# A change to a kernel

A Trainium2 kernel in raw Bass. Each change is traced through the code before it is run; then its result is given, and at the end why.

## The inputs

From the reference program:

~~~python
kernel_name = 'mk_seq_postln_d1_jaxref_r4_920df3'
_drawn_inputs = setup_inputs
def setup_inputs(seed: int=0):
    np.random.seed(seed)
    _w = jnp.asarray
    def _L0_attn_setup():
        import jax, jax.numpy as jnp
        import numpy as np
        B, T, C, H = (2, 512, 256, 16)
        HS = C // H
        def _rope_cos_sin(t, hs):
            pos = jnp.arange(t, dtype=jnp.float32)[:, None]
            i = jnp.arange(1, hs // 2 + 1, dtype=jnp.float32)[None]
            theta = 1.0 / 10000.0 ** (2.0 * (i - 1.0) / hs)
            ang = pos * theta
            return (jnp.cos(ang), jnp.sin(ang))
        def _apply_rope(u, cos, sin):
            u2 = u.reshape(*u.shape[:-1], HS // 2, 2)
            x0, x1 = (u2[..., 0], u2[..., 1])
            c = cos[None, None]
            s = sin[None, None]
            r0 = x0 * c - x1 * s
            r1 = x0 * s + x1 * c
            return jnp.stack([r0, r1], axis=-1).reshape(u.shape)
        key = jax.random.key(seed)
        ks = jax.random.split(key, 5)
        return {'x': jax.random.normal(ks[0], (B, T, C), dtype=jnp.float32), 'W_qkv': jax.random.normal(ks[1], (C, 3 * C), dtype=jnp.float32) * 0.02, 'b_qkv': jax.random.normal(ks[2], (3 * C,), dtype=jnp.float32) * 0.02, 'W_proj': jax.random.normal(ks[3], (C, C), dtype=jnp.float32) * 0.02, 'b_proj': jax.random.normal(ks[4], (C,), dtype=jnp.float32) * 0.02}
    _L0_attn_in = _L0_attn_setup()
    def _L0_ffn_setup():
        import jax, jax.numpy as jnp
        import numpy as np
        B, S, D = (4, 512, 256)
        E = 8
        DFF = 1024
        CAP_FACTOR = 1.25
        key = jax.random.key(seed)
        ks = jax.random.split(key, 4)
        std_gate = float(np.sqrt(0.1 / D))
        inputs = jax.random.normal(ks[0], (B, S, D), dtype=jnp.float32)
        gate_w = jax.random.normal(ks[1], (E, D), dtype=jnp.float32) * std_gate
        w1 = jax.random.normal(ks[2], (E, D, DFF), dtype=jnp.float32) * (1.0 / np.sqrt(D))
        b1 = jnp.zeros((E, DFF), dtype=jnp.float32)
        w2 = jax.random.normal(ks[3], (E, DFF, D), dtype=jnp.float32) * (1.0 / np.sqrt(DFF))
        b2 = jnp.zeros((E, D), dtype=jnp.float32)
        return {'inputs': inputs, 'gate_w': gate_w, 'w1': w1, 'b1': b1, 'w2': w2, 'b2': b2}
    _L0_ffn_in = _L0_ffn_setup()
    _d = {'L0_attn_x': _L0_attn_in['x'], 'L0_attn_W_qkv': _L0_attn_in['W_qkv'], 'L0_attn_b_qkv': _L0_attn_in['b_qkv'], 'L0_attn_W_proj': _L0_attn_in['W_proj'], 'L0_attn_b_proj': _L0_attn_in['b_proj'], 'L0_ffn_gate_w': _L0_ffn_in['gate_w'], 'L0_ffn_w1': _L0_ffn_in['w1'], 'L0_ffn_b1': _L0_ffn_in['b1'], 'L0_ffn_w2': _L0_ffn_in['w2'], 'L0_ffn_b2': _L0_ffn_in['b2']}
    _x0 = _d['L0_attn_x']
    _d['L0_attn_x'] = jax.random.normal(jax.random.fold_in(jax.random.key(seed), 1), (2, 2048, 256), dtype=_x0.dtype)
    del _x0
    return _d
def setup_inputs(seed=0):
    import zlib
    import numpy as np
    out = dict(_drawn_inputs(seed))
    spreads = {'L0_ffn_b1': (0.0, 0.569), 'L0_ffn_b2': (0.0, 0.406)}
    factors = {'L0_attn_W_qkv': 6.14, 'L0_attn_b_qkv': 4.281, 'L0_attn_W_proj': 3.342}
    for name, (base, spread) in spreads.items():
        noise = np.random.default_rng([zlib.crc32(name.encode()), seed]).standard_normal(out[name].shape)
        drawn = base * np.exp(spread * noise) if base else spread * noise
        out[name] = jnp.asarray(drawn.astype(out[name].dtype))
    for name, factor in factors.items():
        out[name] = (out[name] * factor).astype(out[name].dtype)
    return out
~~~

## The kernel

This version passes the check below. Parts that the changes do not touch are left out, as marked.

~~~python
import math
from contextlib import ExitStack
import numpy as np
import concourse.bass as bass
from concourse import mybir
F32 = mybir.dt.float32
BF16 = mybir.dt.bfloat16
F32R = mybir.dt.float32r
U32 = mybir.dt.uint32
ALU = mybir.AluOpType
ACT = mybir.ActivationFunctionType
AX = mybir.AxisListType
P = 128
B, T, C, H = 2, 2048, 256, 16
HS = C // H
KT = C // P
E, DFF = 8, 1024
CAP = math.ceil(1.25 * B * T / E)
CHUNK = 512
NCH = T // CHUNK
TPC = CHUNK // P
QKG = 2 * C // P
SCALE = 1.0 / math.sqrt(HS)
EPS = 1e-5
TERMS = [(0, 0), (0, 1), (1, 0), (1, 1), (0, 2), (2, 0)]
NTERM = len(TERMS)
SROWS = NTERM * HS
NPIECE = 3
KROWS = SROWS + NPIECE
HPU = 4
NG = H // HPU
UNITS = B * NG
VW = HS + 1
OW = P // HPU
# ... lines 35 to 44 left out
CG = C + E
# ... lines 46 to 48 left out
def max_items():
    items, fold_after, turn_at = [], {}, {}
    for at, c in enumerate(ORDER):
# ... lines 52 to 59 left out
        before = ORDER[at - 1]
# ... lines 61 to 65 left out
ITEMS, FOLD_AFTER, TURN_AT = max_items()
# ... lines 67 to 69 left out
LEAD = TURN_AT[NCH - 1] + 10
def max_plan():
# ... lines 72 to 74 left out
    plan, m, seen, done = [], LEAD, 0, 0.0
    for w in width:
        seen += w
        start = m
        while m < LEAD + NRING and done + cost[m % NRING] <= seen / sum(width) * sum(cost) + 1e-6:
# ... lines 80 to 82 left out
    assert m == LEAD + NRING
    return plan
PLAN = max_plan()
class GateTensors:
    def __init__(self, nc, kept, logit_x, gate_c):
        def sb(name, shape, dt=F32):
            return kept.enter_context(nc.sbuf_tensor(name, shape, dt, side="right"))
        self.wproj_s = sb("wproj_s", [P, KT, CG])
# ... lines 91 to 94 left out
        self.logit_x, self.gate_c = logit_x, gate_c
# ... lines 96 to 105 left out
                          (self.bproj_s, "bproj"), (self.bprojT_s, "bprojT"), (self.before_s, "before"), (self.ones_s, "ones16"),
                          (self.prefer_s, "prefer"), (self.slot_base_s, "slot_base"), (self.token_s, "tok0"))
def project_and_attend(nc, x, wqk, wv, bqk, rope_cos, rope_sin, ident, store_d, load_d, causal, o_d, no_rows,
                       slots_d, kept, gate_srcs, gate_sems):
    with ExitStack() as ctx:
        def sb(name, shape, dt=F32, own=ctx):
            return own.enter_context(nc.sbuf_tensor(name, shape, dt))
        def ps(name, shape, dt=F32, own=ctx):
            return own.enter_context(nc.psum_tensor(name, shape, dt))
        def sem(name):
            return ctx.enter_context(nc.semaphore(name))
        logit_x = kept.enter_context(nc.sbuf_tensor("logit_x", [P, B * NCH, TPC, E], F32, side="right"))
        gate_c = kept.enter_context(nc.sbuf_tensor("gate_centred", [P, KT, E], F32, side="right"))
        id_s = sb("p1_id", [P, P])
        mask_s = sb("mask_s", [P, CHUNK])
        v_s = sb("v_s", [P, B, NQT, H, VW])
        q_stack = [sb("q_stack0", [P, NCH, HPU, CHUNK], BF16)]
        k_stack = [sb("k_stack0", [P, NCH, HPU, CHUNK], BF16)]
        part_max = sb("part_max", [P, NQT, HPU, NCH])
        row_max = [sb(f"row_max{c}", [P, NMAXROW]) for c in range(NCH)]
        max_neg = [sb(f"max_neg{c}", [NMAXROW, P]) for c in range(NCH)]
# ... lines 127 to 140 stand in the diff
            hi = [sb(f"hi{i}", [P, QKG, CHUNK], BF16, own=early) for i in range(2)]
            rest_s = [sb(f"rest_s{i}", [P, QKG, CHUNK], own=early) for i in range(2)]
            mid = [sb(f"mid{i}", [P, QKG, CHUNK], BF16, own=early) for i in range(2)]
            low = [sb(f"low{i}", [P, QKG, CHUNK], BF16, own=early) for i in range(2)]
            psP = ps("psP", [P, QKG, CHUNK], own=early)
            psT = ps("psT", [P, KT, CHUNK], own=early)
            psV = ps("psV", [P, 2, CHUNK], own=early)
        scratch = sb("scratch", [P, HPU, CHUNK])
        q_stack.append(sb("q_stack1", [P, NCH, HPU, CHUNK], BF16))
        k_stack.append(sb("k_stack1", [P, NCH, HPU, CHUNK], BF16))
        probs = [sb(f"probs{i}", [P, HPU, CHUNK]) for i in range(NPROB)]
        o_s = [sb(f"o_s{i}", [P, CHUNK]) for i in range(2)]
        held = GateTensors(nc, kept, logit_x, gate_c)
        scores = [ps(f"scores{p}", [P, 2, CHUNK]) for p in range(2)]
        ring = [ps(f"ring{i}", [P, CHUNK]) for i in range(3)]
        out_p = ps("out_p", [P, CHUNK])
        id_loaded = sem("id_loaded")
        mask_loaded = sem("mask_loaded")
        first_loaded = sem("first_unit_loaded")
        first_queries_loaded = [sem(f"first_queries{c}_loaded") for c in range(NCH - 1)]
        v_ones_set = sem("v_ones_set")
# ... lines 162 to 169 left out
        x_turned = sem("x_turned")
        xT_ready = sem("xT_ready")
        qk_projected = sem("qk_projected")
        v_projected = sem("v_projected")
        multiplied = sem("multiplied")
        roped = sem("roped")
# ... lines 176 to 178 left out
        low_ready = sem("low_ready")
        v_ready = sem("v_ready")
        pieces_stored = [sem(f"pieces_stored{i}") for i in range(2)]
        CHUNKS = B * NCH
        PIECE_DMAS = 16 * NPIECE * QKG
        ones_set = sem("ones_row_set")
# ... lines 185 to 193 left out
        ring_full = sem("ring_full")
        ring_read = sem("ring_read")
# ... lines 196 to 205 left out
        def _(sp):
            def load_x(n):
                if n >= 2:
                    sp.wait_ge(x_turned, n - 1)
                sp.dma_start(xin[n % 2][:], x[n // NCH, n % NCH]).then_inc(x_loaded[n % 2], 16)
            def store_piece(n, piece, g):
                k, ready, tile = ((0, hi_ready, hi), (1, mid_ready, mid), (2, low_ready, low))[piece]
                cols = slice(n % NCH * CHUNK, (n % NCH + 1) * CHUNK)
                sp.wait_ge(ready, QKG * n + g + 1)
                sp.dma_start(store_d[n // NCH, k, g // 2, g % 2, :, :, cols],
                             tile[n % 2][:, g, :]).then_inc(pieces_stored[n % 2], 16)
            def load_first_keys(row_groups):
                for r in row_groups:
                    sp.dma_start(k_stack[0][r * HS:(r + 1) * HS], load_d[0, TERMS[r][1], 1, 0].rearrange(
                        "d j (c t) -> d c j t", t=CHUNK)).then_inc(first_loaded, 16)
            def load_first_queries(c, loaded):
                for r in range(NTERM):
                    sp.dma_start(q_stack[0][r * HS:(r + 1) * HS, c],
# ... lines 224 to 231 left out
            sp.dma_start(wqk_s[:], wqk).then_inc(wqk_loaded, 16)
            sp.dma_start(bqk_s[:], bqk).then_inc(wqk_loaded, 16)
            sp.dma_start(gate_s[:], gate_srcs["gate"]).then_inc(gate_loaded, 16)
            for part, cols in enumerate((slice(0, CHUNK), slice(CHUNK, T))):
                sp.dma_start(cos_s[:, cols], rope_cos[:, cols]).then_inc(rope_loaded[part], 16)
                sp.dma_start(sin_s[:, cols], rope_sin[:, cols]).then_inc(rope_loaded[part], 16)
                if part == 0:
                    sp.dma_start(wv_s[:, :, 0:C], wv).then_inc(wv_loaded, 16)
                    load_x(1)
            sp.dma_start(mask_s[:], causal).then_inc(mask_loaded, 16)
            for n in range(CHUNKS):
                if n + 2 < CHUNKS:
# ... lines 244 to 261 left out
            def load_chunk(b, g, i, c):
                cols = slice(c * CHUNK, (c + 1) * CHUNK)
                for r, (qp, kp) in enumerate(TERMS):
                    rows = slice(r * HS, (r + 1) * HS)
                    for stack, side, piece in ((q_stack, 0, qp), (k_stack, 1, kp)):
                        sp.dma_start(stack[i][rows, c],
                                     load_d[b, piece, side, g, :, :, cols]).then_inc(stack_loaded[i][c], 16)
            def load_max(c, i, uses):
                sp.wait_ge(max_cut[c], N_CUT * uses)
                for pc in range(NPIECE):
                    sp.dma_start(q_stack[i][SROWS + pc:SROWS + pc + 1, c], max_rows[c][pc][:]).then_inc(max_loaded[c], 16)
# ... lines 273 to 294 left out
            def unit(u, b, g, i, last, two_ahead):
                if last:
# ... lines 297 to 305 left out
                if last:
# ... lines 307 to 310 left out
                if not last:
# ... lines 312 to 319 left out
            sp.wait_ge(x_turned, CHUNKS)
            sp.wait_ge(v_projected, 2 * CHUNKS)
            sp.wait_ge(multiplied, 8 * CHUNKS)
            sp.wait_ge(roped, QKG * CHUNKS)
            sp.wait_ge(low_ready, QKG * CHUNKS)
            for i in range(2):
                sp.wait_ge(pieces_stored[i], PIECE_DMAS * CHUNKS // 2)
            for c in ORDER:
                load_chunk(0, 1, 1, c)
            half = NG // 2
            for k in range(0, half):
                for i in range(2):
                    u = 2 * k + i
                    unit(u, 0, u, i, False, (k, 2 - 2 * k + i))
            for k in range(0, half - 1):
                for i in range(2):
                    unit(2 * k + NG + i, 1, 2 * k + i, i, False, (1, 2 * k + 2 + i))
            unit(UNITS - 2, B - 1, NG - 2, 0, False, None)
            unit(UNITS - 1, B - 1, NG - 1, 1, True, None)
            sp.wait_ge(slots_filled, 16 * UNITS)
            for i in range(2):
                sp.wait_ge(o_stored[i], 1 + 16 * UNITS * NCH // 2)
        @block.tensor
        def _(pe):
            def turn(n):
                pe.wait_ge(x_loaded[n % 2], 16 * (n // 2 + 1))
                if n:
                    pe.wait_ge(xT_ready, KT * n)
                for kt in range(KT):
                    for t in range(TPC):
                        last = nc.tensor.transpose(psT[:, kt, t * P:(t + 1) * P],
                                                   xin[n % 2][:, t, kt * P:(kt + 1) * P], id_s[:])
                last.then_inc(x_turned, 1)
            def project_side(n, side):
                for g in (2 * side, 2 * side + 1):
# ... lines 355 to 363 stand in the diff
                    pe.wait_ge(gate_centred, 2)
                else:
# ... lines 366 to 372 stand in the diff
            turn(0)
            pe.wait_ge(wqk_loaded, 32)
            for n in range(CHUNKS):
                pe.wait_ge(xT_ready, KT * (n + 1))
                project_side(n, 0)
                if n == 0:
                    pe.wait_ge(gate_loaded, 16)
                    pe.wait_ge(mean_set, 1)
                    for kt in range(KT):
# ... lines 382 to 395 stand in the diff
                    pe.wait_ge(multiplied, 8 * CHUNKS)
                pe.wait_ge(exp_done[p], NSTEP * u + n)
                for hh in range(2):
                    j = 2 * p + hh
                    last = nc.tensor.matmul(scores[p][:, hh, off:CHUNK],
                                            k_stack[i][0:KROWS, kb // TPC, j, kb % TPC * P:(kb % TPC + 1) * P],
                                            q_stack[i][0:KROWS, c, j, off:CHUNK],
                                            start=True, stop=True)
                last.then_inc(scores_ready[p], 1)
            def pv_step(u, i, n):
                c, kb, off = STEPS[n]
                b, g = u // NG, u % NG
                for p in range(2):
                    pe.wait_ge(exp_done[p], NSTEP * u + n + 1)
                if n in DIAG:
                    pe.wait_ge(masked, len(DIAG) * u + DIAG.index(n) + 1)
                if u == 0 and n == 0:
                    pe.wait_ge(v_ready, 4 * CHUNKS)
                    pe.wait_ge(out_cleared, 1)
                if kb == 0:
                    pe.wait_ge(o_copied, 1 + NCH * u + NCH - 1 - c)
                for j in range(HPU):
                    last = nc.tensor.matmul(out_p[j * OW:j * OW + VW, off:CHUNK],
                                            v_s[:, b, kb, g * HPU + j, :], probs[n % NPROB][:, j, off:CHUNK],
                                            start=(kb == 0), stop=(n == LAST[c]))
                last.then_inc(pv_done, 1)
            def max_item(u, i, m, uses):
                qt, t, j, heads, w, diag = ITEMS[m]
                if m == 0 or (qt >= TPC * (NCH - 1) and t < NCH - 1 and (qt, j) == (TPC * (NCH - 1), 0)):
                    if u == 0:
                        pe.wait_ge(first_loaded, 16 * N_LOAD)
                    else:
                        pe.wait_ge(stack_loaded[i][t], 16 * N_LOAD * (uses - 1 + i))
# ... lines 429 to 435 stand in the diff
                for h in range(heads):
                    last = nc.tensor.matmul(slot[:, h * w:(h + 1) * w],
                                            q_stack[i][0:SROWS, qt // TPC, j + h, qt % TPC * P:(qt % TPC + 1) * P],
                                            k_stack[i][0:SROWS, t, j + h, 0:w], start=True, stop=True)
                last.then_inc(ring_full, 1)
            def turn_maxima(c, u, m):
                pe.wait_ge(folded[c], u + 1)
                pe.wait_ge(ring_read, NRING * u + m - 2)
                nc.tensor.transpose(ring[m % 3][0:NMAXROW, 0:P], row_max[c][:], id_s[:]).then_inc(ring_full, 1)
            def maxima(u, i, uses, first, stop):
                for m in range(first, stop):
                    if isinstance(ITEMS[m], int):
                        turn_maxima(ITEMS[m], u, m)
                    else:
                        max_item(u, i, m, uses)
            def items(u, i, uses, first, stop, ahead):
                maxima(u, i, uses[0], min(first, NRING), min(stop, NRING))
                if stop <= NRING:
                    return
                if ahead:
                    maxima(u + 1, 1 - i, uses[1], max(first, NRING) - NRING, max(stop, NRING) - NRING)
                elif first <= NRING:
                    turn_maxima(0, u + 1, 0)
            def chunk_waits(u, n):
                c, kb, _ = STEPS[n]
                if kb == 0:
                    pe.wait_ge(max_loaded[c], MAX_PRIMED[c] + MAX_DMAS * (u + 1))
            def step(u, i, uses, n, ahead, behind):
                first, stop = PLAN[n]
                second, third = min(first + 1, stop), min(first + 3, stop)
                chunk_waits(u, n)
                score_pair(u, i, n, 0)
                items(u, i, uses, first, second, ahead)
                score_pair(u, i, n, 1)
                items(u, i, uses, second, third, ahead)
                if behind:
                    pv_step(*behind)
                items(u, i, uses, third, stop, ahead)
            def unit(u, i, uses, ahead):
                for n in range(LAG, NSTEP):
                    step(u, i, uses, n, ahead, (u, i, n - LAG))
                for n in range(NSTEP - LAG, NSTEP):
                    if ahead:
# ... lines 479 to 485 stand in the diff
            for k in range(0, UNITS // 2 - 1):
                unit(2 * k, 0, (k + 1, k + 1), True)
                unit(2 * k + 1, 1, (k + 1, k + 2), True)
            unit(UNITS - 2, 0, (UNITS // 2, UNITS // 2), True)
            unit(UNITS - 1, 1, (UNITS // 2,), False)
        @block.scalar
# ... lines 492 to 501 stand in the diff
                act.wait_ge(roped, QKG * n + g + 1)
                nc.scalar.activation(hi[n % 2][:, g, :], roped_s[n % 2][:, g, :], ACT.Copy).then_inc(hi_ready, 1)
            def cut_mid(n, g):
                act.wait_ge(rest_ready, QKG * n + g + 1)
                nc.scalar.activation(mid[n % 2][:, g, :], rest_s[n % 2][:, g, :], ACT.Copy).then_inc(mid_ready, 1)
# ... lines 507 to 521 stand in the diff
                for g in (0, 1):
                    cut_hi(n, g)
# ... lines 524 to 530 stand in the diff
                    copy_v(n, 1)
                for g in (0, 1):
# ... lines 533 to 538 stand in the diff
                    act.wait_ge(scores_ready[p], NSTEP * u + n + 1)
                    if p == 0:
                        act.wait_ge(pv_done, NSTEP * u + n + 1)
                    nc.scalar.activation(probs[n % NPROB][:, 2 * p:2 * p + 2, off:CHUNK], scores[p][:, :, off:CHUNK],
                                         ACT.Exp, scale=SCALE).then_inc(exp_done[p], 1)
            def copy_o(u, c):
                act.wait_ge(pv_done, NPROB + NSTEP * u + LAST[c] + 1)
                act.wait_ge(o_stored[c % 2], 1 + 16 * (2 * u + (NCH - 1 - c) // 2))
                nc.scalar.activation(o_s[c % 2][:], out_p[:], ACT.Copy).then_inc(o_copied, 1)
            def unit(u, follows):
                for n in range(NSTEP):
                    exp_step(u, n)
                    if n == LAG - 1 and follows:
                        copy_o(u - 1, 0)
                    for c in ORDER:
                        if n - LAG == LAST[c]:
                            copy_o(u, c)
            act.wait_ge(rest_ready, QKG * CHUNKS)
            act.wait_ge(pieces_stored[0], PIECE_DMAS * CHUNKS // 2)
            unit(0, False)
            for u in range(1, UNITS):
                unit(u, True)
            copy_o(UNITS - 1, 0)
        @block.vector
        def _(dve):
            def multiply(n, side):
                at, cols = 8 * n + 4 * side, slice(n % NCH * CHUNK, (n % NCH + 1) * CHUNK)
                dve.wait_ge(rope_loaded[min(n % NCH, 1)], 32)
                for half in range(2):
                    g = 2 * side + half
                    dve.wait_ge(qk_projected, QKG * n + g + 1)
                    if at >= 8:
                        dve.wait_ge(roped, (at - 8) // 2 + 2)
                    for table, to in ((cos_s, 3 * half), (sin_s, 2 - half)):
                        nc.vector.scalar_tensor_tensor(prod[side][:, to, :], psP[:, g, :], bqk_s[:, g:g + 1],
                                                       table[:, cols], ALU.add, ALU.mult).then_inc(multiplied, 1)
            def combine(n, side):
                at = 8 * n + 4 * side
                if n >= 2:
                    dve.wait_ge(rest_ready, QKG * (n - 2) + 2 * side + 2)
                    dve.wait_ge(hi_ready, QKG * (n - 2) + 2 * side + 2)
                dve.wait_ge(multiplied, at + 4)
                for half, op in ((0, ALU.subtract), (1, ALU.add)):
                    nc.vector.tensor_tensor(roped_s[n % 2][:, 2 * side + half, :], prod[side][:, 2 * half, :],
                                            prod[side][:, 2 * half + 1, :], op).then_inc(roped, 1)
            def rest(n, side):
                for g in (2 * side, 2 * side + 1):
                    if n >= 2:
                        dve.wait_ge(low_ready, QKG * (n - 2) + g + 1)
                    dve.wait_ge(hi_ready, QKG * n + g + 1)
                    dve.wait_ge(roped, QKG * n + g + 1)
                    nc.vector.tensor_tensor(rest_s[n % 2][:, g, :], roped_s[n % 2][:, g, :], hi[n % 2][:, g, :],
                                            ALU.subtract).then_inc(rest_ready, 1)
            nc.vector.memset(mean_s[:], 1.0 / C).then_inc(mean_set, 1)
            nc.vector.memset(v_s[:, :, :, :, HS:VW].rearrange("p b t h w -> p (b t) (h w)"), 1.0).then_inc(v_ones_set, 1)
            nc.vector.memset(row_max[0][:], 0.0).then_inc(folded[0], 1)
            dve.wait_ge(v_ones_set, 1)
            dve.wait_ge(wqk_loaded, 32)
            for n in range(CHUNKS):
                multiply(n, 0)
                if n == 0:
                    dve.wait_ge(gate_means, 1)
                    centre = psV[:, 0, 0:E].unsqueeze(1).to_broadcast([P, KT, E])
                    nc.vector.tensor_tensor(wv_s[:, :, C:CG], gate_s[:], centre, ALU.subtract).then_inc(gate_centred, 1)
                    nc.vector.tensor_tensor(gate_c[:], gate_s[:], centre, ALU.subtract).then_inc(gate_centred, 1)
                if n:
                    rest(n - 1, 1)
                combine(n, 0)
                multiply(n, 1)
# ... lines 608 to 614 stand in the diff
            dve.wait_ge(mask_loaded, 16)
            def read_max(u, m):
                qt, t, j, heads, w, diag = ITEMS[m]
                if heads > 1:
                    first = scratch[:, j, 0:heads * w].rearrange("p (h w) -> p h w", h=heads)
                    pairs = 2 * NCH * u + 2 * (NCH - 1 - t) + j // 2
                    dve.wait_ge(pair_read, 1 + pairs)
                    dve.wait_ge(ring_full, NRING * u + m + 1)
                    nc.vector.tensor_tensor(first, ring[m % 3][:, 0:heads * w].rearrange("p (h w) -> p h w", h=heads),
                                            mask_s[:, CHUNK - P:CHUNK].unsqueeze(1).to_broadcast([P, heads, P]),
                                            ALU.add).then_inc(ring_read, 1)
                    dve.wait_ge(ring_read, NRING * u + m + 1)
                    nc.vector.tensor_reduce(part_max[:, qt, j:j + heads, t], first, axis=AX.X,
                                            op=ALU.max).then_inc(pair_read, 1)
                elif diag:
                    full = in_register(dve, NRING * u + m + 1)
                    read = in_register(dve, NRING * u + m - 3) if m > 3 else None
                    dve.wait_ge(ring_full, full)
                    if m > 3:
                        dve.wait_ge(ring_read, read)
                    nc.vector.tensor_tensor_reduce(out=scratch[:, j, 0:w], in0=ring[m % 3][:, 0:w],
                                                   in1=mask_s[:, CHUNK - w:CHUNK], scale=1.0, scalar=LOWEST,
# ... lines 637 to 652 left out
                nc.vector.tensor_scalar(max_neg[c][:], ring[m % 3][0:NMAXROW, 0:P], -1.0, None,
                                        ALU.mult).then_inc(ring_read, 1)
            for u in range(0, UNITS):
                for m, item in enumerate(ITEMS):
                    if isinstance(item, int):
                        negate_maxima(item, u, m)
                    else:
                        read_max(u, m)
                    if m in FOLD_AFTER:
                        fold(u, FOLD_AFTER[m], m)
            negate_maxima(0, UNITS, 0)
            dve.wait_ge(gate_sems[3], 16 * NCH)
            nc.vector.reciprocal(held.den[0][:], held.den[0][:]).then_inc(gate_sems[4], 1)
        @block.gpsimd
        def _(pool):
            nc.gpsimd.memset(k_stack[0][SROWS:KROWS], 1.0).then_inc(ones_set, 1)
            pool.wait_ge(ones_set, 1)
            for n in range(CHUNKS):
                if n >= 2:
                    pool.wait_ge(pieces_stored[n % 2], PIECE_DMAS * (n // 2))
                for g in range(QKG):
# ... lines 674 to 686 stand in the diff
                pool.wait_ge(ring_read, NRING * u + m + 1)
                nc.gpsimd.tensor_copy(first, max_neg[c][:]).then_inc(max_cut[c], 1)
                pool.wait_ge(max_cut[c], N_CUT * u + 1)
                nc.gpsimd.tensor_tensor(max_rest[:], max_neg[c][:], first, ALU.subtract).then_inc(max_cut[c], 1)
                pool.wait_ge(max_cut[c], N_CUT * u + 2)
                nc.gpsimd.tensor_copy(second, max_rest[:]).then_inc(max_cut[c], 1)
                pool.wait_ge(max_cut[c], N_CUT * u + 3)
                nc.gpsimd.tensor_tensor(third, max_rest[:], second, ALU.subtract).then_inc(max_cut[c], 1)
            def mask(u, n):
                off = STEPS[n][2]
                for p in range(2):
                    pool.wait_ge(exp_done[p], NSTEP * u + n + 1)
                block_ = probs[n % NPROB][:, :, off:off + P]
                nc.gpsimd.affine_select(out=block_, in_=block_, compare_op=ALU.is_ge, fill=0.0, base=0,
                                        pattern=[[0, HPU], [1, P]], channel_multiplier=-1).then_inc(masked, 1)
# ... lines 702 to 707 stand in the diff
                        mask(u, n)
                    for m in range(first, stop):
                        v, k = u + m // NRING, m % NRING
                        if isinstance(ITEMS[k], int) and (v < UNITS or k == TURN_AT[0]):
                            cut_maxima(ITEMS[k], v, k if v < UNITS else 0)
        return held
RW = C + 4
PROB, TOKEN = C, C + 1
NOWHERE = 1.0e6
NROWS = 3
TILES = B * T // P
NBLK = CAP // P
FT = DFF // P
assert CAP == NBLK * P
def project_and_gate(nc, gate_srcs, held, gate_sems, ident, slots_d, out_d, w_whole, w_first):
    with ExitStack() as ctx:
        def sb(name, shape, dt=F32):
            return ctx.enter_context(nc.sbuf_tensor(name, shape, dt))
        def ps(name, shape, dt=F32):
            return ctx.enter_context(nc.psum_tensor(name, shape, dt))
        def sem(name):
            return ctx.enter_context(nc.semaphore(name))
# ... lines 730 to 733 left out
        logit_x, gate_c = held.logit_x, held.gate_c
# ... lines 735 to 739 left out
        bias_rows = sb("bias_rows", [P, CG], BF16)
# ... lines 741 to 858 left out
        def _(pe):
            pe.wait_ge(all_primed, 1)
            pe.wait_ge(w_loaded, 16 * N_CONST)
            for k in range(KT):
                for c in range(KT):
                    last = nc.tensor.matmul(gate_y[:, k, :], wprojT_s[:, c, k, :], gate_c[:, c, :],
                                            start=(c == 0), stop=(c == KT - 1))
            last.then_inc(gate_projected, 1)
            pe.wait_ge(gate_y_ready, 1)
            nc.tensor.matmul(psD[:, 0:CG], bv_s[:, 0, :], wproj_s[:, 0, :], start=True, stop=False)
            for c in range(KT):
                nc.tensor.matmul(psD[:, C:CG], bprojT_s[:, c, :], gate_c[:, c, :], start=False, stop=False)
            nc.tensor.matmul(psD[:, 0:CG], bv_s[:, 1, :], wproj_s[:, 1, :], start=False,
                             stop=True).then_inc(v_bias_projected, 1)
            def project(n, tiles):
# ... lines 874 to 877 left out
                for t in tiles:
                    if n:
                        nc.tensor.matmul(psC[:, t, 0:CG], ones_s[0:BIAS_AT[-1] + 1, :], bias_rows[0:BIAS_AT[-1] + 1, :],
                                         start=True, stop=False)
                    for kt in range(KT):
                        last = nc.tensor.matmul(psC[:, t, 0:CG], yT[n % 2][:, kt, t * P:(t + 1) * P], wproj_s[:, kt, :],
                                                start=(n == 0 and kt == 0), stop=(n > 0 and kt == KT - 1))
                    if n:
                        last.then_inc(projected, 1)
            def first_bias():
                pe.wait_ge(set_up, 3 + NROWS)
                pe.wait_ge(bias_cut, 5)
                for t in range(TPC):
                    nc.tensor.matmul(psC[:, t, 0:CG], ones_s[0:BIAS_AT[-1] + 1, :], bias_rows[0:BIAS_AT[-1] + 1, :],
                                     start=False, stop=True).then_inc(projected, 1)
            def rank_chunk(n):
# ... lines 894 to 900 left out
                for t in range(TPC):
                    last = nc.tensor.matmul(counts, ones_s[:], onehot[:, t, :], start=(t == 0), stop=(t == TPC - 1))
                last.then_inc(ranks_ready, 1)
# ... lines 904 to 912 left out
        def _(act):
# ... lines 914 to 917 left out
            nc.scalar.activation(wproj_s[:, :, C:CG], gate_y, ACT.Copy).then_inc(gate_y_ready, 1)
            act.wait_ge(bias_ready, 1)
            nc.scalar.activation(bias_hi[:], bias_s[:], ACT.Copy).then_inc(bias_cut, 1)
            first, second, third = (slice(at, at + 1) for at in BIAS_AT)
            nc.scalar.activation(bias_rows[first, 0:C], bias_s[first, :], ACT.Copy).then_inc(bias_cut, 1)
            act.wait_ge(bias_rest, 1)
            nc.scalar.activation(bias_mid[:], bias_r1[:], ACT.Copy).then_inc(bias_cut, 1)
            nc.scalar.activation(bias_rows[second, 0:C], bias_r1[second, :], ACT.Copy).then_inc(bias_cut, 1)
            act.wait_ge(bias_rest, 2)
            nc.scalar.activation(bias_rows[third, 0:C], bias_r2[third, :], ACT.Copy).then_inc(bias_cut, 1)
# ... lines 928 to 936 left out
            def tokens(n):
                act.wait_ge(rows_ready, TPC * n + 1)
                nc.scalar.activation(rows[n % NROWS][:, :, TOKEN], token_s[:], ACT.Copy,
                                     bias=float(CHUNK * n)).then_inc(tokens_ready, 1)
            def plain_rows(n, i):
# ... lines 942 to 944 left out
                for t in range(TPC):
                    nc.scalar.activation(plain[i][:, t, :], rows[n % NROWS][:, t, 0:C], ACT.Copy,
# ... lines 947 to 954 left out
        def _(dve):
# ... lines 956 to 973 left out
            def cut_bias():
                dve.wait_ge(v_bias_projected, 1)
                nc.vector.tensor_tensor(bias_s[:], psD[:, 0:C], bproj_s[:], ALU.add).then_inc(bias_ready, 1)
                nc.vector.tensor_tensor(logit_x[:].rearrange("p n t e -> p (n t) e"), logit_x[:].rearrange("p n t e -> p (n t) e"),
                                        psD[:, C:CG].unsqueeze(1).to_broadcast([P, NC3 * TPC, E]),
# ... lines 979 to 1001 left out
            def choose(n):
# ... lines 1003 to 1005 left out
                nc.vector.tensor_tensor(raw[:], psC[:, :, C:CG], logit_x[:, n], ALU.add).then_inc(raw_ready, 1)
# ... lines 1007 to 1088 left out
def experts(nc, slots_d, w_whole, w1, b1, w2, b2, ident, out_d):
    with ExitStack() as ctx:
        def sb(name, shape, dt=F32):
            return ctx.enter_context(nc.sbuf_tensor(name, shape, dt))
        def ps(name, shape, dt=F32):
            return ctx.enter_context(nc.psum_tensor(name, shape, dt))
        def sem(name):
            return ctx.enter_context(nc.semaphore(name))
# ... lines 1097 to 1121 left out
        PAIRS = [(blk, kt) for blk in range(NBLK) for kt in range(KT)]
# ... lines 1123 to 1180 left out
        def _(pe):
            def turn(e, i, uses, groups):
                if groups[0] == 0:
                    pe.wait_ge(xe_loaded[i], 48 * uses)
                for s in groups:
# ... lines 1186 to 1188 left out
                    for at, (blk, kt) in enumerate(group):
                        last = nc.tensor.transpose(psX[s % 2][:, at * P:(at + 1) * P],
                                                   xe[i][:, blk, kt * P:(kt + 1) * P], id_s[:])
                    last.then_inc(turned, 1)
            def up(e, i):
                pe.wait_ge(w_lo_ready, NCUT * e + NCUT // 2)
                pe.wait_ge(x_lo_ready, NT * (e + 1))
                for ft in range(FT):
# ... lines 1197 to 1199 left out
                    for part, (b0, b1_) in enumerate(PARTS):
                        out = psH[2 * (ft % 2) + part][:, 0:(b1_ - b0) * P]
                        for kt in range(KT):
                            hi, lo = (x[i][:].rearrange("p (b k) q -> p b k q", k=KT)[:, b0:b1_, kt, :]
                                      for x in (x_hi, x_lo))
                            nc.tensor.matmul(out, w_hi[i][0][:, kt, cols], hi, start=(kt == 0), stop=False)
                            nc.tensor.matmul(out, w_hi[i][0][:, kt, cols], lo, start=False, stop=False)
                            last = nc.tensor.matmul(out, w_lo[i][0][:, kt, cols], hi,
                                                    start=False, stop=(kt == KT - 1))
                        last.then_inc(up_done, 1)
            def down(e, i, uses_next):
                pe.wait_ge(w_lo_ready, NCUT * (e + 1))
                for blk in range(NBLK):
# ... lines 1213 to 1218 left out
                    for ft in range(FT):
# ... lines 1220 to 1223 left out
                        last = nc.tensor.matmul(out, h_lo[:, ft, slots], w_hi[i][1][:, ft, :],
                                                start=False, stop=(ft == FT - 1))
                    last.then_inc(y_done, 1)
# ... lines 1227 to 1238 left out
        def _(act):
            def take_turn(e, i, groups):
                for s in groups:
                    group = TURNS[s]
                    act.wait_ge(turned, NT * e + s + 1)
                    nc.scalar.activation(x_hi[i][:, 4 * s:4 * s + len(group), :].rearrange("p a q -> p (a q)"),
                                         psX[s % 2][:, 0:len(group) * P], ACT.Copy).then_inc(x_hi_ready, 1)
# ... lines 1246 to 1254 left out
            def cut_weights(e, i, piece):
# ... lines 1256 to 1258 left out
                nc.scalar.activation(w_hi[i][m][:, part, :], w_whole[m][:, part, :],
                                     ACT.Copy).then_inc(w_hi_ready, 1)
# ... lines 1261 to 1283 left out
        def _(dve):
# ... lines 1285 to 1325 left out
            def finish(e, i, uses, last=False):
# ... lines 1327 to 1329 left out
                for blk in range(NBLK):
# ... lines 1331 to 1333 left out
                    if blk and not last:
                        cut_rows(e + 1, 1 - i, TURNS_AFTER.get(blk - 1, ()))
                    if blk in UP_CUTS and not last:
# ... lines 1337 to 1349 left out
            finish(E - 1, 1, E // 2, last=True)
# ... lines 1351 to 1376 left out
def constants():
# ... lines 1378 to 1380 left out
    theta = (1.0 / np.float32(10000.0) ** (2.0 * (row % (HS // 2)).astype(np.float32) / HS)).astype(np.float32)
# ... lines 1382 to 1399 left out
def program(nc, a, out, scratch):
# ... lines 1401 to 1405 left out
    gate_srcs = {"y": heads[:, :, 0:HS, :].rearrange("n h (d k) q -> n h d (k q)", k=KT), "x": x3,
                 "den": [parts[n, :, HS] for n in range(B * NCH)],
# ... lines 1408 to 1413 left out
    with ExitStack() as kept:
        gate_sems = (kept.enter_context(nc.semaphore("w3_loaded")),
                     [kept.enter_context(nc.semaphore(f"loaded{i}")) for i in range(2)],
                     [kept.enter_context(nc.semaphore(f"x_in{i}")) for i in range(2)],
                     kept.enter_context(nc.semaphore("den_loaded")),
                     kept.enter_context(nc.semaphore("den_inverted")),
                     kept.enter_context(nc.semaphore("rden_stored")))
# ... lines 1421 to 1427 left out
        w_whole = (kept.enter_context(nc.sbuf_tensor("w1_whole", [P, KT, DFF], F32)),
                   kept.enter_context(nc.sbuf_tensor("w2_whole", [P, FT, C], F32)))
# ... lines 1430 to 1433 left out
def kernel(L0_attn_x, L0_attn_W_qkv, L0_attn_b_qkv, L0_attn_W_proj, L0_attn_b_proj, L0_ffn_gate_w,
# ... lines 1435 to 1437 left out
    w = np.asarray(L0_attn_W_qkv).reshape(C, H, 3, HS)
    bias = np.asarray(L0_attn_b_qkv).reshape(H, 3, HS)
    arrays = {
        "x": np.asarray(L0_attn_x),
        "wqk": w[:, :, 0:2].reshape(C, H, 2, HS // 2, 2).transpose(0, 2, 4, 1, 3).reshape(C, 2 * C),
        "wv": w[:, :, 2].reshape(C, C),
        "bqk": bias[:, 0:2].reshape(H, 2, HS // 2, 2).transpose(1, 3, 0, 2).reshape(QKG, P).T,
# ... lines 1445 to 1460 left out
    scratch = [nc.dram_tensor(n, s, dt, kind="Internal").ap() for n, s, dt in (
        ("pieces_d", [B, NPIECE, 2 * C, T], BF16),
        ("o_d", [B * NCH, NG, P, CHUNK], F32), ("rd_d", [B * NCH, H, CHUNK], F32), ("slots_d", [E * CAP, RW], F32))]
    program(nc, a, out, scratch)
    return run_bass_kernel_spmd(nc, [arrays], core_ids=[0]).results[0]["out"]
~~~

## The check

Each version is built for the chip and then run in the instruction-level simulator with its race detector on. The run must end, and the outputs must be finite and agree with the reference within bounds. A version can fail by a data race, a semaphore race, a deadlock, NaN or inf, wrong values, a read of memory that it has not written, or a refusal by the build. The simulator fills memory that was never written with NaN and refuses most reads of bytes that still belong to an earlier tile. The race detector takes semaphore waits and drains, with what follows from them, as order. Queue order serves between TensorE's matmuls and transposes, except in the row-tile case below; on another engine it does not order a compute instruction's write after an earlier compute instruction's read, whatever the distance. It also counts as data races, when nothing orders them, two engines on one PSUM bank and 32-partition quadrant, reads included; two matmuls from different row tiles of one tiling mode into one bank and quadrant; and two Pool instructions in which different Q7 cores both read or both write the same 16 partitions, the cores being counted from each operand's start partition. A wait on an engine's compute instruction covers its earlier compute instructions. Most reads of SBUF or PSUM bytes last written under another tensor's name are refused, padding included.

## Change 1, to the kernel above

~~~diff
--- before.py
+++ after.py
@@ -127,14 +127,14 @@
         max_rest = sb("max_rest", [NMAXROW, P])
         max_rows = [[sb(f"max_rows{c}_{piece}", [NMAXROW, P], BF16) for piece in range(NPIECE)] for c in range(NCH)]
         bqk_s = sb("bqk_s", [P, QKG])
+        wv_s = sb("wv_s", [P, KT, CG])
         with ExitStack() as early:
             wqk_s = sb("wqk_s", [P, KT, 2 * C], own=early)
-            wv_s = sb("wv_s", [P, KT, CG], own=early)
             gate_s = sb("gate_s", [P, KT, E], own=early)
             mean_s = sb("mean_s", [P, P], own=early)
             cos_s = sb("cos_s", [P, T], own=early)
             sin_s = sb("sin_s", [P, T], own=early)
-            xT = [sb(f"xT{i}", [P, KT, CHUNK], own=early) for i in range(2)]
+            xT = [sb(f"xT{i}", [P, KT, CHUNK], own=early) for i in range(NCH)]
             xin = [sb(f"xin{i}", [P, TPC, C], own=early) for i in range(2)]
             prod = [sb(f"prod{i}", [P, 4, CHUNK], own=early) for i in range(2)]
             roped_s = [sb(f"roped_s{i}", [P, QKG, CHUNK], own=early) for i in range(2)]
@@ -355,9 +355,21 @@
                     if n:
                         pe.wait_ge(multiplied, 8 * (n - 1) + 4 * side + 2 * (g % 2 + 1))
                     for kt in range(KT):
-                        last = nc.tensor.matmul(psP[:, g, :], wqk_s[:, kt, g * P:(g + 1) * P], xT[n % 2][:, kt, :],
+                        last = nc.tensor.matmul(psP[:, g, :], wqk_s[:, kt, g * P:(g + 1) * P], xT[n % NCH][:, kt, :],
                                                 start=(kt == 0), stop=(kt == KT - 1))
                     last.then_inc(qk_projected, 1)
+            def project_late_v(q, t):
+                n = NCH + q // 2
+                if q == 0:
+                    pe.wait_ge(multiplied, 8 * CHUNKS)
+                elif q >= 2:
+                    pe.wait_ge(v_ready, 4 * NCH + 2 * (q - 1))
+                for kt in range(KT):
+                    at = (2 * (q % 2) + t) * P
+                    last = nc.tensor.matmul(scores[q % 2][:, t, 0:CG], xT[n % NCH][:, kt, at:at + P], wv_s[:, kt, :],
+                                            start=(kt == 0), stop=(kt == KT - 1))
+                if t:
+                    last.then_inc(v_projected, 1)
             def project_v(n, half):
                 if n == 0 and half == 0:
                     pe.wait_ge(wv_loaded, 16)
@@ -366,7 +378,7 @@
                     pe.wait_ge(v_ready, 2 * (2 * n + half))
                 for t in (2 * half, 2 * half + 1):
                     for kt in range(KT):
-                        last = nc.tensor.matmul(psV[:, t % 2, 0:CG], xT[n % 2][:, kt, t * P:(t + 1) * P], wv_s[:, kt, :],
+                        last = nc.tensor.matmul(psV[:, t % 2, 0:CG], xT[n % NCH][:, kt, t * P:(t + 1) * P], wv_s[:, kt, :],
                                                 start=(kt == 0), stop=(kt == KT - 1))
                 last.then_inc(v_projected, 1)
             pe.wait_ge(id_loaded, 16)
@@ -382,14 +394,15 @@
                         last = nc.tensor.matmul(psV[:, 0, 0:E], mean_s[:], gate_s[:, kt, :],
                                                 start=(kt == 0), stop=(kt == KT - 1))
                     last.then_inc(gate_means, 1)
-                else:
+                elif n < NCH:
                     project_v(n, 0)
                 if n + 1 < CHUNKS:
                     turn(n + 1)
                 project_side(n, 1)
                 if n == 0:
                     project_v(n, 0)
-                project_v(n, 1)
+                if n < NCH:
+                    project_v(n, 1)
             def score_pair(u, i, n, p):
                 c, kb, off = STEPS[n]
                 if u == 0 and n == 0:
@@ -429,7 +442,7 @@
                 if u == 0 and t == qt // TPC < NCH - 1 and (qt % TPC, j) == (0, 0):
                     pe.wait_ge(first_queries_loaded[t], 16 * NTERM)
                 if u == 0 and m == 2:
-                    pe.wait_ge(v_ready, 4 * CHUNKS)
+                    pe.wait_ge(v_ready, 4 * NCH)
                 if u or m >= 3:
                     pe.wait_ge(ring_read, NRING * u + m - 2)
                 slot = ring[m % 3][:, 0:heads * w]
@@ -479,7 +492,11 @@
                         step(u + 1, 1 - i, uses[1:], n + LAG - NSTEP, ahead, (u, i, n))
                     else:
                         pv_step(u, i, n)
-            maxima(0, 0, 1, 0, LEAD)
+            for tile in range(2 * CHUNKS):
+                maxima(0, 0, 1, 4 * tile, 4 * tile + 4)
+                project_late_v(tile // 2, tile % 2)
+            maxima(0, 0, 1, 8 * CHUNKS, LEAD)
+            pe.wait_ge(v_ready, 4 * CHUNKS)
             pe.wait_ge(ones_set, 1)
             for n in range(LAG):
                 step(0, 0, (1,), n, True, None)
@@ -492,10 +509,10 @@
         def _(act):
             def turned(n):
                 act.wait_ge(x_turned, n + 1)
-                if n >= 2:
-                    act.wait_ge(v_projected, 2 * (n - 1))
+                if n >= NCH:
+                    act.wait_ge(v_projected, 2 * (n - NCH + 1))
                 for kt in range(KT):
-                    nc.scalar.activation(xT[n % 2][:, kt, :], psT[:, kt, :], ACT.Copy).then_inc(xT_ready, 1)
+                    nc.scalar.activation(xT[n % NCH][:, kt, :], psT[:, kt, :], ACT.Copy).then_inc(xT_ready, 1)
             def cut_hi(n, g):
                 if n >= 2 and g == 0:
                     act.wait_ge(pieces_stored[n % 2], PIECE_DMAS * (n // 2))
@@ -507,15 +524,16 @@
             def copy_v(n, half):
                 act.wait_ge(v_projected, 2 * n + half + 1)
                 first = n % NCH * TPC + 2 * half
+                bank = psV if n < NCH else scores[half]
                 nc.scalar.activation(v_s[:, n // NCH, first:first + 2, :, 0:HS],
-                                     psV[:, :, 0:C].rearrange("p t (h d) -> p t h d", d=HS),
+                                     bank[:, :, 0:C].rearrange("p t (h d) -> p t h d", d=HS),
                                      ACT.Copy).then_inc(v_ready, 1)
-                nc.scalar.activation(logit_x[:, n, 2 * half:2 * half + 2, :], psV[:, :, C:CG],
+                nc.scalar.activation(logit_x[:, n, 2 * half:2 * half + 2, :], bank[:, :, C:CG],
                                      ACT.Copy).then_inc(v_ready, 1)
             turned(0)
             act.wait_ge(v_ones_set, 1)
             for n in range(CHUNKS):
-                if n:
+                if 0 < n < NCH:
                     copy_v(n, 0)
                 if n + 1 < CHUNKS:
                     turned(n + 1)
@@ -524,7 +542,8 @@
                 if n:
                     for g in (2, 3):
                         cut_mid(n - 1, g)
-                copy_v(n, 1 if n else 0)
+                if n < NCH:
+                    copy_v(n, 1 if n else 0)
                 for g in (2, 3):
                     cut_hi(n, g)
                 if n == 0:
@@ -533,6 +552,9 @@
                     cut_mid(n, g)
             for g in (2, 3):
                 cut_mid(CHUNKS - 1, g)
+            for n in range(NCH, CHUNKS):
+                for half in range(2):
+                    copy_v(n, half)
             def exp_step(u, n):
                 off = STEPS[n][2]
                 for p in range(2):
@@ -608,7 +630,7 @@
                 rest(n, 0)
                 combine(n, 1)
             rest(CHUNKS - 1, 1)
-            dve.wait_ge(v_ready, 4 * CHUNKS)
+            dve.wait_ge(v_ready, 4 * NCH)
             nc.vector.memset(out_p[:], 0.0).then_inc(out_cleared, 1)
             dve.wait_ge(folded[0], 1)
             dve.wait_ge(max_loaded[0], MAX_PRIMED[0])
@@ -674,13 +696,6 @@
                     pool.wait_ge(mid_ready, QKG * n + g + 1)
                     nc.gpsimd.tensor_tensor(low[n % 2][:, g, :], rest_s[n % 2][:, g, :], mid[n % 2][:, g, :],
                                             ALU.subtract).then_inc(low_ready, 1)
-            pool.wait_ge(x_turned, CHUNKS)
-            pool.wait_ge(v_projected, 2 * CHUNKS)
-            pool.wait_ge(multiplied, 8 * CHUNKS)
-            pool.wait_ge(roped, QKG * CHUNKS)
-            pool.wait_ge(low_ready, QKG * CHUNKS)
-            nc.gpsimd.memset(k_stack[1][SROWS:KROWS], 1.0).then_inc(ones_set, 1)
-            pool.wait_ge(ones_set, 2)
             def cut_maxima(c, u, m):
                 first, second, third = (rows[:] for rows in max_rows[c])
                 pool.wait_ge(max_loaded[c], 1 + MAX_DMAS * u)
@@ -702,6 +717,13 @@
             for m in range(LEAD):
                 if isinstance(ITEMS[m], int):
                     cut_maxima(ITEMS[m], 0, m)
+            pool.wait_ge(x_turned, CHUNKS)
+            pool.wait_ge(v_projected, 2 * CHUNKS)
+            pool.wait_ge(multiplied, 8 * CHUNKS)
+            pool.wait_ge(roped, QKG * CHUNKS)
+            pool.wait_ge(low_ready, QKG * CHUNKS)
+            nc.gpsimd.memset(k_stack[1][SROWS:KROWS], 1.0).then_inc(ones_set, 1)
+            pool.wait_ge(ones_set, 2)
             for u in range(0, UNITS):
                 for n, (first, stop) in enumerate(PLAN):
                     if n in DIAG:
~~~

### Trace

1. Hunks in diff order.
 - Allocation: `wv_s` moves out of `early`, and `xT` goes from 2 to `NCH` = 4 buffers.
 - PE: `xT[n % NCH]`, and a new `project_late_v(q, t)` that writes `scores[q % 2][:, t, 0:CG]`.
 - PE loop: `project_v` runs only for n < 4.
 - PE `max_item`: the m == 2 wait falls to `v_ready` 16.
 - PE lead-in: 16 trips of four items plus one late tile, then the remaining items, then a `v_ready` 32 wait.
 - ACT: `turned` waits only from n = 4, `copy_v` picks `psV` or `scores[half]`, and late copies follow the last `cut_mid`.
 - DVE: the wait before the `out_p` memset falls to 16.
 - Pool: the `k_stack[1]` memset and its waits move behind the lead-in `cut_maxima` calls.

2. SBUF, early block, relative bytes. wqk 0–4096, gate –4160, mean –4672, cos –12864, sin –21056, xT 21056–37440, xin –45632, prod –62016, roped –78400, hi –86592, rest –102976, mid –111168, low –119360. The printed left tensors ahead of it sum to about 79184 with `wv_s` (2112), taking NMAXROW = 16. The peak is near 198544, plus about 1088 on the right side. The usable size is about 212992, so more than 5 KiB remains. The late total grows only by 2112; the sizes of `held` are left out.

3. Which late tensors lie over `xT`, now that PE reads it during the maxima? Scratch is 0–8192, `q_stack1` 8192–24576, `k_stack1` 24576–40960, probs from 40960. DVE writes scratch during the lead-in, but that covers only wqk, gate, mean and part of cos. PE's reads precede `ring_full`. DVE's cos reads are covered by `dve.wait_ge(multiplied, at + 4)`, which reaches 64 in the last `combine`. `gate_centred` was waited by PE before `ring_full`. No lead-in scratch write reaches `xT`.

4. `q_stack1` and `k_stack1` do cover `xT`. SP's `load_chunk(0, 1, 1, c)` follows `sp.wait_ge(v_projected, 2 * CHUNKS)`. Early increments are 4 × 2 = 8 and late ones 8 (one per q at t = 1), total 16. So value 16 means that the last late matmul is done. Pool's memset waits on the same 16 and on `x_turned` 8 for xin. ACT's own writes to `xT` precede PE's reads through `xT_ready`. Ordered.

5. `xT` reuse. `turned(4)` waits `v_projected` 2, the end of `project_v(0, 1)`, which stands after `project_side(0, 1)` on PE; `turned(7)` waits 8, chunk 3. A wait covers earlier PE work. Chunks 2 and 3 write fresh buffers and need no wait. The buffers then hold chunks 4 to 7, nothing later overwrites them, and late q = 0..7 reads n = 4,4,5,5,6,6,7,7. Tile offsets `(2 * (q % 2) + t) * P` are 0, 128, 256, 384. Correct data.

6. PSUM banks: psP 0–3, psT 4–5, psV 6–7; later `scores` 0–3, ring 4–6, `out_p` 7. The first late matmul overwrites psP banks after `multiplied` 64, so DVE's reads are finished. Each t has its own bank, and `start=(kt == 0)` clears that one only. Q = 2 reuses `scores[0]` after `v_ready` 16 + 2 = 18, exactly both copies of q = 0; q = 7 waits 28, both copies of q = 5. The copy for q waits `v_projected` 2n + half + 1: n = 4, half 0 gives 9; n = 7, half 1 gives 16. `scores[half]` equals `scores[q % 2]`. While ACT reads one pair of banks, PE writes the other pair or a ring bank, and DVE uses ring or bank 7.

7. Lowered `v_ready` waits. Early copies are 8 calls with two increments each: 16 = 4·NCH. Ring[2] at m == 2 and `out_p` both alias only psV, whose last ACT reads end at 16. Ring[0] and ring[1] alias psT; `xT_ready` 16 was waited at n = 7. The DVE gate read of psV ended before `gate_centred` 2. These waits remain sufficient.

8. Could the first score matmul overwrite a late tile still being copied, or PV use incomplete V? `pe.wait_ge(v_ready, 4 * CHUNKS)` stands before the first `step`, and ACT supplies 16 + 16 = 32. Both close.

9. Item count: does the loop overrun LEAD? The four query tiles of chunk 3 give 48 off-diagonal items and 2+4+4+4 diagonal ones, 62 in all, if the order starts with chunk 3, as `NCH - 1 - c` suggests. Its turn cannot come before its last item, so LEAD is at least 72 and 64 fits; every m is visited once.

10. Deadlock. PE trip 0 needs DVE reads of items; DVE needs `hi_ready` and `v_ready` 16, both issued by ACT before its late copies. ACT's late copy needs `v_projected` 9, which PE gives after items 0–3. Does an item depend on SP work behind SP's `v_projected` 16 wait? The items wait on `first_loaded` and `first_queries_loaded`. The printed code after that wait issues `load_chunk(0, 1, 1, c)` and `unit` calls, while the calls of the first loaders are in lines left out; nothing printed puts them behind. Priming of `max_loaded` is also left out. No cycle is visible.

11. Pool's removed early block. Its waits on `x_turned`, `v_projected`, `multiplied`, `roped` and `low_ready` ordered only the memset; lead-in `cut_maxima` touches `max_rows`, `max_rest` and `max_neg`, all outside `early`. Leaving the memset ahead of them would have needed late V first; now the first of the cuts runs without it. PE waits only `ones_set` 1, for `k_stack[0]`. Unit 1 reads the ones row of `k_stack[1]` after `max_loaded` for unit 1, which follows `max_cut` increments made after `pool.wait_ge(ones_set, 2)`. Ordered.

12. Probs shift against early buffers. `exp_step` on ACT follows `scores_ready`, and the PE step ahead of it waits on `max_loaded`, which SP fills for unit 0 only after its waits on every `pieces_stored`, `low_ready` and `roped` if all its unit-0 `load_max` calls, in lines left out, stand behind them; ACT itself waits on `rest_ready` for all chunks before `unit(0, False)`. The new overlaps (xin[1], prod, roped) are covered by that `rest_ready` wait. Right-side `held` tensors may reach mid or low; their loads are in lines left out, and the printed block shows no write ahead of those SP waits.

13. Names and operands. The late `copy_v` reads `scores` under the name that wrote it, columns 0:264. `wv_s` columns 256:264 come from DVE before `gate_centred`. Operands are SBUF to PSUM for PE and PSUM to SBUF for ACT, both legal.

14. Weighing: the riskiest access is the late read of `xT`, under the second stacks; SP's and Pool's `v_projected` 16 waits close it. The remaining doubt lies in SP lines left out that could form a cycle. The forecast is a pass.

Verdict before the run: it passes the check (chance of passing: 85 in 100).

### Result

The version passed the check. It also gave the right result on a Trainium2 chip.

## Why change 1 passed

A near version failed with a data race:

~~~text
RaceCondition: Single-core race (core 0)
WRITE(scratch) without proper synchronization with prior op READ(wv_s) which is PE instruction #169, but this WRITE is only synchronized with PE instructions through #166.
Prior Instruction I-1122 :  PE Matmult wait:S[multiplied]>=64 out=[dt.float32@scores0_set:[[1024, 128], [1, 264]]] in=[dt.float32@wv_s_set:[[528, 128], [1, 264]], dt.float32@xT0_set:[[1024, 128], [1, 128]]] start_tensor_calc=True stop_tensor_calc=False tile_size=(128, 128) tile_position=(0, 0) 
[cut]
~~~

From that version to this one:

~~~diff
--- before.py
+++ after.py
@@ -128,7 +128,7 @@
         max_rows = [[sb(f"max_rows{c}_{piece}", [NMAXROW, P], BF16) for piece in range(NPIECE)] for c in range(NCH)]
         bqk_s = sb("bqk_s", [P, QKG])
+        wv_s = sb("wv_s", [P, KT, CG])
         with ExitStack() as early:
             wqk_s = sb("wqk_s", [P, KT, 2 * C], own=early)
-            wv_s = sb("wv_s", [P, KT, CG], own=early)
             gate_s = sb("gate_s", [P, KT, E], own=early)
             mean_s = sb("mean_s", [P, P], own=early)
@@ -697,11 +697,4 @@
                     nc.gpsimd.tensor_tensor(low[n % 2][:, g, :], rest_s[n % 2][:, g, :], mid[n % 2][:, g, :],
                                             ALU.subtract).then_inc(low_ready, 1)
-            pool.wait_ge(x_turned, CHUNKS)
-            pool.wait_ge(v_projected, 2 * CHUNKS)
-            pool.wait_ge(multiplied, 8 * CHUNKS)
-            pool.wait_ge(roped, QKG * CHUNKS)
-            pool.wait_ge(low_ready, QKG * CHUNKS)
-            nc.gpsimd.memset(k_stack[1][SROWS:KROWS], 1.0).then_inc(ones_set, 1)
-            pool.wait_ge(ones_set, 2)
             def cut_maxima(c, u, m):
                 first, second, third = (rows[:] for rows in max_rows[c])
@@ -725,4 +718,11 @@
                 if isinstance(ITEMS[m], int):
                     cut_maxima(ITEMS[m], 0, m)
+            pool.wait_ge(x_turned, CHUNKS)
+            pool.wait_ge(v_projected, 2 * CHUNKS)
+            pool.wait_ge(multiplied, 8 * CHUNKS)
+            pool.wait_ge(roped, QKG * CHUNKS)
+            pool.wait_ge(low_ready, QKG * CHUNKS)
+            nc.gpsimd.memset(k_stack[1][SROWS:KROWS], 1.0).then_inc(ones_set, 1)
+            pool.wait_ge(ones_set, 2)
             for u in range(0, UNITS):
                 for n, (first, stop) in enumerate(PLAN):
~~~

The easiest place to break was `wv_s`. `project_late_v` reads it while the lead-in maxima already run on DVE, and those write `scratch`, the first tensor allocated after the `early` block.

In the near version `wv_s` came second in `early`, at bytes 4096 to 6208 of that block. `scratch` takes bytes 0 to 8192, so its slices j = 2 and 3 lie on `wv_s`.

The message names exactly this pair: WRITE(scratch) against the PE read of `wv_s` in instruction #169, the write being ordered only through #166. The wait on `multiplied` >= 64, the output in scores0 and the `xT0` operand mark it as the first late matmul (q = 0, t = 0, kt = 0). DVE's `ring_full` wait covers the item it reads, not a late matmul that PE issues afterwards; likely that wait is what reaches #166.

`wv_s = sb("wv_s", [P, KT, CG])` without `own=early` takes it out from under `scratch`. The new bytes below `scratch` are `wqk_s`, `gate_s`, `mean_s` and part of `cos_s`, all finished with by then. `xT` starts at 21056, beyond `scratch`; the second stacks over it wait for `v_projected` 16.

The moved Pool memset is not in the message. The deciding rule, semaphore order between engines on the same bytes, comes from the check and the message. The near version on a chip: not run.

The trace in hindsight. Steps 2 to 4 carried the verdict: the layout, `scratch` at 0 to 8192, and the wait for 16. But step 3 asked only about `xT`. The trace counted `wv_s` among the earlier tensors and never said that leaving it in `early` would put it under `scratch`, which is the hazard the near run shows.

Step 10 is false: "which PE gives after items 0–3". `if t:` increments only in tile 1, so `v_projected` 9 comes after items 0 to 7.

Step 12 rested on left-out calls: "which SP fills for unit 0 only after its waits". No printed line places the unit-0 `load_max`, and the call for chunk 3 in fact stands ahead of those waits; what orders ACT's first probs write is its own wait on `rest_ready` before `unit(0, False)`. Its list of new overlaps, "(xin[1], prod, roped)", also misses the last 576 bytes of `xin[0]`: by the trace's own numbers `xin[0]` ends at 41536 and probs start at 40960. Steps 2 (NMAXROW), 9 (item order) and 10 (first loaders) also used unseen lines. The pass settles the doubts about space and a cycle.

To carry over. When matmuls are moved past the point where a later allocation group becomes live, place every operand they read, weights as well as activations, against the first tensors of that group, and check that each writer's wait covers the moved reads.
